# A change to a kernel

A Trainium2 kernel in raw Bass. Each change is traced through the code before it is run; then its result is given, and at the end why.

## The inputs

From the reference program:

~~~python
kernel_name = 'mk_decoder_postln_d2_seqx_r8_6ccbb5'
~~~

The reference program's inputs, by name, type and shape:

~~~text
x: float32 [4, 512, 128]
ctx_1024: float32 [4, 154, 128]
L0_attn_W_qkv: float32 [128, 384]
L0_attn_q_scale: float32 [128]
L0_attn_k_scale: float32 [128]
L0_attn_W_out: float32 [128, 128]
L0_xattn_Wq: float32 [128, 128]
L0_xattn_bq: float32 [128]
L0_xattn_Wk: float32 [128, 128]
L0_xattn_bk: float32 [128]
L0_xattn_Wv: float32 [128, 128]
L0_xattn_bv: float32 [128]
L0_xattn_Wo: float32 [128, 128]
L0_xattn_bo: float32 [128]
L0_ffn_gate_w: float32 [128, 8]
L0_ffn_gate_b: float32 [8]
L0_ffn_expert_w: float32 [8, 128, 128]
L0_ffn_expert_b: float32 [8, 128]
L1_attn_Wq: float32 [128, 128]
L1_attn_bq: float32 [128]
L1_attn_Wk: float32 [128, 128]
L1_attn_bk: float32 [128]
L1_attn_Wv: float32 [128, 128]
L1_attn_bv: float32 [128]
L1_attn_Wo: float32 [128, 128]
L1_attn_bo: float32 [128]
L1_xattn_Wq: float32 [128, 8, 128]
L1_xattn_Wkv: float32 [128, 8, 256]
L1_xattn_Wproj: float32 [8, 128, 128]
L1_xattn_b_proj: float32 [128]
L1_ffn_w_gate: int32 [384, 128]
L1_ffn_w_up: int32 [384, 128]
L1_ffn_w_down: int32 [128, 384]
~~~

## The kernel

This version passes the check below. Parts that the changes do not touch are left out, as marked.

~~~python
# ... lines 1 to 4 stand in the diff
BF16 = mybir.dt.bfloat16
I32 = mybir.dt.int32
ALU = mybir.AluOpType
ACT = mybir.ActivationFunctionType
AX = mybir.AxisListType
P = 128
B, S, D = 4, 512, 128
NB = S // P
H, HD = 16, 8
NQ = H // 4
C = 154
CR = C - P
CP = P + 32
XH = 8
E = 8
HID = 384
HC = HID // P
HEAD_SCALE = float(HD) ** -0.5
X_SCALE = float(D) ** -0.5
LN_EPS, QK_EPS = 1e-5, 1e-6
MASKED = -1e30
Q_PARTS = [0, 0, 0, 1, 1, 2]
K_PARTS = [0, 1, 2, 0, 1, 0]
# ... lines 28 to 33 stand in the diff
    "xk": (2,), "xv": (3,), "xq": (1,), "qkv": (0, 1, 2, 3), "qkT": (0, 1),
    "wT": (6, 7), "wM": (6, 7),
    "x2T": (5,), "gate": (6,), "gT": (5,), "mb": (6,), "ex": (6, 7),
    "x3T": (5,), "lk": (6,), "lq": (7,), "lv": (5,), "kp": (6,), "A": (7,), "KV": (5,),
    "lo": (6, 7), "G": (6, 7), "Vm": (6, 7), "Vr": (6, 7),
    "x4T": (5,), "XS": (6, 7), "PT": (5,), "PR": (5,), "XO": (6, 7), "XOT": (6,),
    "x5T": (5,), "hid": (6, 7), "down": (6,),
}
SELF_PIECES = []
for pair in (0, 2):
    SELF_PIECES += [[(0, pair, 3)], [(0, pair + 1, 3)],
                    [(0, pair, 2), (384, pair, 0)], [(0, pair + 1, 2), (384, pair + 1, 0)],
                    [(0, pair, 1), (256, pair + 1, 1)]]
SELF_T_PIECES = ([[(0, h, 0)] for h in range(4)]
                 + [[(0, h, 1), (384, h, 3)] for h in range(4)]
                 + [[(0, h, 2), (256, h + 1, 2)] for h in (0, 2)])
PV_PARTS = ((0,), (1, 3), (2,))
X_PIECES = [[(0, pair, q), (C, pair + 1, q)] for q in range(NB) for pair in (0, 2)]
PIECES = SELF_PIECES, X_PIECES
T_UNITS = len(SELF_T_PIECES), 5
AHEAD = 4
SETUP_TRANSPOSES = B + 3 * XH // 4 + 1 + 3
SETUP_PRODUCTS = 2 * XH // 4 + 1
def attention_steps(b, a):
    units, t_units = len(PIECES[a]), T_UNITS[a]
    for t in range(NQ + 2):
        for i in range(AHEAD):
            if t < NQ:
                yield b, "S", a, t, i
            if i == 1 and t >= 2:
                yield b, "PV", a, t - 2, 2
                yield b, "PV_out", a, t - 2
        for i in range(max(units - AHEAD, t_units)):
            if t < NQ and AHEAD + i < units:
                yield b, "S", a, t, AHEAD + i
            if 1 <= t <= NQ and i < t_units:
                yield b, "ST", a, t - 1, i
            if i == 3 and t >= 2:
                yield b, "cT", a, t - 2
# ... lines 73 to 142 left out
    for n, step in enumerate(context_steps(b)):
# ... lines 144 to 174 left out
    at = 0
    for i, step in enumerate(a):
# ... lines 177 to 179 left out
        at = upto
# ... lines 181 to 194 left out
    for step in steps:
# ... lines 196 to 198 left out
        if step[1] == "PV":
            if step[4] != 2:
                continue
            step = step[:4]
        n = turn.get(step[1], 0)
        turn[step[1]] = n + 1
        bank = banks[n % len(banks)]
        place[step] = bank, count[bank]
        count[bank] += 1
    return place
def build(nc, x, ctx_1024, L0_attn_W_qkv, L0_attn_q_scale, L0_attn_k_scale, L0_attn_W_out,
          L0_xattn_Wq, L0_xattn_bq, L0_xattn_Wk, L0_xattn_bk, L0_xattn_Wv, L0_xattn_bv,
          L0_xattn_Wo, L0_xattn_bo, L0_ffn_gate_w, L0_ffn_gate_b, L0_ffn_expert_w,
          L0_ffn_expert_b, L1_attn_Wq, L1_attn_bq, L1_attn_Wk, L1_attn_bk, L1_attn_Wv,
          L1_attn_bv, L1_attn_Wo, L1_attn_bo, L1_xattn_Wq, L1_xattn_Wkv, L1_xattn_Wproj,
          L1_xattn_b_proj, L1_ffn_w_gate, L1_ffn_w_up, L1_ffn_w_down, out):
    steps = list(schedule())
    place = plan(steps)
    with ExitStack() as stack:
        def sb(name, shape, dt=F32):
            return stack.enter_context(nc.sbuf_tensor(name, shape, dt))
        def sem(name):
            return stack.enter_context(nc.semaphore(name))
        psum = stack.enter_context(nc.psum_tensor("psum", [P, 8, 512], F32))
        bank_filled = [sem(f"bank_filled{n}") for n in range(8)]
        bank_drained = [sem(f"bank_drained{n}") for n in range(8)]
        def bank(key):
            return psum[:, place[key][0], :]
        def filled(eng, key):
            k, n = place[key]
            eng.wait_ge(bank_filled[k], n + 1)
            return psum[:, k, :]
        def drained(eng, key):
            k, n = place[key]
            eng.wait_ge(bank_drained[k], n + 1)
        def drains(ins, key):
            return ins.then_inc(bank_drained[place[key][0]], 1)
# ... lines 236 to 241 stand in the diff
        maskT = sb("maskT", [P, P], BF16)
        X0 = sb("X0", [P, 2, NB, D])
        X = {n: sb(name, [P, NB, D]) for n, name in ((1, "X1"), (2, "X2"), (3, "X35"), (4, "X4"))}
        X[5] = X[3]
        XB = [sb("XB_attn", [P, NB, D]), sb("XB_rest", [P, NB, D])]
        Y = [sb("Y_attn", [P, NB, D]), sb("Y_rest", [P, NB, D])]
        xT = {n: sb(name, [P, S]) for n, name in ((0, "xT01"), (2, "xT24"), (3, "xT35"))}
        xT |= {1: xT[0], 4: xT[2], 5: xT[3]}
        stats = [sb(f"stats{n}", [P, NB, 6]) for n in range(2)]
        moments = [sb(f"moments{n}", [P, NB, 2]) for n in range(2)]
        rstd = [sb(f"rstd{n}", [P, NB]) for n in range(2)]
        shift = [sb(f"shift{n}", [P, NB]) for n in range(2)]
        qkstats = sb("qkstats", [P, NB, 2, 6])
        qkmoments = sb("qkmoments", [P, NB, 2, 2])
        qkrstd = sb("qkrstd", [P, NB, 2])
        qkshift = sb("qkshift", [P, NB, 2])
        wqkv = sb("wqkv", [P, 3 * D])
        wqkv_p = sb("wqkv_p", [P, 3 * D])
        cols = sb("cols", [P, 16])
        COL = {n: i for i, n in enumerate(
            ("q_scale", "k_scale", "xbq", "xbk", "lbq", "lbk", "lbv", "bproj"))}
        QS, XBQ = 8, 9
        def col(i):
            i = COL.get(i, i)
            return cols[:, i:i + 1]
        wout = sb("wout", [P, D])
        Q6 = [sb(f"Q6_{n}", [P, H, S], BF16) for n in range(2)]
        K6 = [sb("K6_0", [P, H, S], BF16), sb("K6_1", [P, H, CP], BF16)]
        EX = sb("EX", [P, 10, 512])
        REST = sb("REST", [P, 8 * S])
        def within(t, at, n, m):
            return t[:, at:at + n * m].rearrange("p (n m) -> p n m", n=n)
        flat_ex = EX[:, :, :].rearrange("p u q -> p (u q)")
        qkf = within(flat_ex, 0, 2, S)
        rest = within(flat_ex, 2 * S, 2, S)
        qkn = within(flat_ex, 4 * S, 2, S).rearrange("p w (n d) -> p w n d", n=NB)
        lexp = within(REST, 0, 2, S)
        lpos = within(REST, 2 * S, 2, S)
        phi = within(REST, 4 * S, 2, S)
        kp = within(REST, 6 * S, NB, D)
        AT = within(REST, 7 * S, NB, P)
        XPT = within(REST, 0, XH, S // 2)
        XPR = within(REST, 4 * S, 2, S // 2)
        XE = within(REST, 5 * S, 8, C).rearrange("p (n h) c -> p n h c", n=2)
        htanh = within(REST, 0, HC, S)
        hT = within(REST, 3 * S, HC, S)
        xoT = xT[5]
        parts = sb("parts", [P, 2, 3, S], BF16)
        xparts = sb("xparts", [P, 2, 3, S], BF16)
        V = sb("V", [P, NB, H, 32])
        VX = sb("VX", [P, H, 32])
        VXR = sb("VXR", [P, NQ, P])
# ... lines 294 to 299 left out
        ctx = sb("ctx", [P, NB, H, HD])
        ctxT = sb("ctxT", [P, S])
        cx = sb("cx", [P, B, D])
        cxr = sb("cxr", [CR, B, D])
        cT = sb("cT", [P, B, CP])
        xwq = sb("xwq", [P, 2, D])
        xwk = sb("xwk", [P, 2, D])
        xwv = sb("xwv", [P, D])
        xwo = sb("xwo", [P, D])
        rows = sb("rows", [P, 4, D])
        BV, BO, LBO, LBV = range(4)
        gw = sb("gw", [P, E])
        gb = sb("gb", [P, E])
        ew = sb("ew", [P, E, D])
        eb = sb("eb", [NB * E, NB, D])
        gl = sb("gl", [P, NB, E])
        ge = sb("ge", [P, NB, E])
        gs = sb("gs", [P, NB])
        gr = sb("gr", [P, NB])
        gT = sb("gT", [NB * E, P])
        lw = sb("lw", [P, 4, D])
        lwT = sb("lwT", [P, 3, D])
        lwv = sb("lwv", [P, D])
        bvb = sb("bvb", [P, P])
        vaug = sb("vaug", [P, NB, D + 2])
        state = sb("state", [P, 3, D + 1])
        den = sb("den", [P, NB])
        aT = sb("aT", [P, XH, D])
        mv = sb("mv", [P, XH, D])
        VM = sb("VM", [P, XH, D])
        VR = sb("VR", [P, 2, D])
        GP = sb("GP", [P, XH * C + 2 * 4 * CP])
        G = GP[:, 0:XH * C].rearrange("p (h c) -> p h c", h=XH)
        XP = GP[:, XH * C:].rearrange("p (n c) -> p n c", n=2)
        nxmax = sb("nxmax", [P, 2, 4])
        xsum = sb("xsum", [P, 2, 4])
        xrs = sb("xrs", [P, 2, 4])
        fT = sb("fT", [P, 3, HID])
        raw = Q6[1][:, :, :].rearrange("p h t -> p (h t)").bitcast(F32)
        rq = raw[:, 0:XH * D].rearrange("p (h e) -> p h e", h=XH)
        rkv = raw[:, XH * D:3 * XH * D].rearrange("p (h e) -> p h e", h=XH)
        wp = raw[:, 3 * XH * D:4 * XH * D].rearrange("p (h e) -> p h e", h=XH)
        fi = xparts[:, :, :, :].rearrange("p a b t -> p (a b t)")[:, 0:6 * HID].bitcast(
# ... lines 343 to 354 stand in the diff
        ff_ready = sem("ff_ready")
        bvb_ready = sem("bvb_ready")
        eb_loaded = sem("eb_loaded")
        dve_step = sem("dve_step")
        pool_step = sem("pool_step")
        v_copied = sem("v_copied")
        qk_stats_ready = sem("qk_stats_ready")
        qk_rstd_ready = sem("qk_rstd_ready")
        qk_shift_ready = sem("qk_shift_ready")
        part0_ready = sem("part0_ready")
        parts_ready = [sem("parts_ready0"), sem("parts_ready1")]
        qk_placed = [sem("qk_placed0"), sem("qk_placed1")]
        mparts_ready = sem("mparts_ready")
        max_placed = [sem("max_placed0"), sem("max_placed1")]
        ex_used = sem("ex_used")
        stats_ready = [sem(f"stats_ready{n}") for n in range(6)]
        shift_ready = [sem(f"shift_ready{n}") for n in range(6)]
        rstd_ready = [sem(f"rstd_ready{n}") for n in range(6)]
        x_ready = [None] + [sem(f"x_ready{n}") for n in range(1, 7)]
        xb_ready = [sem("xb_ready0"), sem("xb_ready1")]
        gate_shifted = sem("gate_shifted")
        gate_exps = sem("gate_exps")
        gates_ready = sem("gates_ready")
        phi_clamped = sem("phi_clamped")
        phi_exps = sem("phi_exps")
        phi_ready = sem("phi_ready")
        vaug_ready = sem("vaug_ready")
        xmax_ready = sem("xmax_ready")
        xrs_ready = sem("xrs_ready")
        xp_ready = sem("xp_ready")
        pads_ready = sem("pads_ready")
        htanh_ready = sem("htanh_ready")
        q_cleared = sem("q_cleared")
        stored = sem("stored")
        N_EARLY, N_LATE = 16, 13
        QK_DMAS = len(Q_PARTS) + len(K_PARTS)
        block = stack.enter_context(nc.Block())
        @block.sync
        def _(sp):
# ... lines 394 to 397 left out
            def head_column(vec):
                return vec.rearrange("(h d) -> d h", d=HD)
            def load_x(b):
                sp.dma_start(X0[:, b % 2, :, :], x[b].rearrange("(n p) d -> p n d", p=P)
                             ).then_inc(x_loaded[b], 16)
            load_x(0)
            sp.dma_start(wqkv[:, :], L0_attn_W_qkv).then_inc(qkv_loaded, 16)
            sp.dma_start(col("q_scale"), head_column(L0_attn_q_scale),
                         allow_slow_non_contiguous=True).then_inc(qkv_loaded, 16)
            sp.dma_start(col("k_scale"), head_column(L0_attn_k_scale),
                         allow_slow_non_contiguous=True).then_inc(qkv_loaded, 16)
            early = [
                (wout[:, :], L0_attn_W_out),
                (cx[:, :, :], ctx_1024[:, 0:P, :].rearrange("b p d -> p b d")),
                (cxr[:, :, :], ctx_1024[:, P:C, :].rearrange("b p d -> p b d")),
                (xwq[:, 0, :], L0_xattn_Wq), (xwk[:, 0, :], L0_xattn_Wk),
                (xwv[:, :], L0_xattn_Wv), (xwo[:, :], L0_xattn_Wo),
                (rows[:, BV:BV + 1, :].rearrange("p o d -> p (o d)"), row(L0_xattn_bv)),
                (rows[:, BO:BO + 1, :].rearrange("p o d -> p (o d)"), row(L0_xattn_bo)),
                (rows[:, LBO:LBO + 1, :].rearrange("p o d -> p (o d)"), row(L1_attn_bo)),
                (col("xbq"), head_column(L0_xattn_bq)), (col("xbk"), head_column(L0_xattn_bk)),
                (col("lbq"), column(L1_attn_bq)), (col("lbk"), column(L1_attn_bk)),
                (col("lbv"), column(L1_attn_bv)), (col("bproj"), column(L1_xattn_b_proj)),
            ]
            assert len(early) == N_EARLY
            late = [
                (gw[:, :], L0_ffn_gate_w), (gb[:, :], row(L0_ffn_gate_b)),
                (ew[:, :, :], L0_ffn_expert_w.rearrange("e d f -> d e f")),
                (lw[:, 0, :], L1_attn_Wq), (lw[:, 1, :], L1_attn_Wk),
                (lw[:, 2, :], L1_attn_Wo), (lw[:, 3, :], L1_attn_Wv),
                (rq, L1_xattn_Wq), (rkv, L1_xattn_Wkv),
                (wp, L1_xattn_Wproj.rearrange("h e o -> e h o")),
                (fi[:, 0, :].rearrange("p (c d) -> p c d", c=HC),
                 L1_ffn_w_gate.rearrange("(c p) d -> p c d", p=P)),
                (fi[:, 1, :].rearrange("p (c d) -> p c d", c=HC),
                 L1_ffn_w_up.rearrange("(c p) d -> p c d", p=P)),
                (fi[:, 2, :], L1_ffn_w_down),
            ]
            assert len(late) == N_LATE
            for dst, src in early:
                sp.dma_start(dst, src, allow_slow_non_contiguous=True).then_inc(early_loaded, 16)
            for dst, src in late:
                sp.dma_start(dst, src).then_inc(late_loaded, 16)
# ... lines 441 to 449 stand in the diff
                    sp.dma_start(to[HD * s:HD * s + HD, :, 0:n],
                                 (xparts if a else parts)[:, w, part, 0:n]
                                 ).then_inc(qk_placed[a], 16)
            def mT(b, a, g):
                drained(sp, (b, "mT", a, g))
                for p in range(3):
                    sp.dma_start(
                        Q6[a][MAX_ROW + p:MAX_ROW + p + 1, 4 * g:4 * g + 4, :].rearrange(
                            "o h (n q) -> o (h n) q", q=P),
                        mrows[16 * p:16 * p + 16, g % 2, :]).then_inc(max_placed[a], 16)
            def moments_(b, n):
                if n == 0 and b + 2 < B:
                    drained(sp, (b, "out", 0))
                    load_x(b + 2)
            def norm(b, n):
                if n == 5:
                    sp.wait_ge(x_ready[6], NB * (b + 1))
                    sp.dma_start(out[b].rearrange("(n p) d -> p n d", p=P), XB[1][:, :, :]
# ... lines 468 to 474 stand in the diff
            load_x(1)
            work = {"qkT": lambda b, w: place_parts(0, b, w), "xk": lambda b: place_parts(1, b, 1),
                    "xq": lambda b: place_parts(1, b, 0), "mT": mT, "moments": moments_,
                    "norm": norm, "wT": wT}
            for b, what, *at in steps:
                if what in work:
                    work[what](b, *at)
            sp.wait_ge(stored, 16 * B)
        @block.gpsimd
        def _(pool):
            done = [0]
            def step(ins):
# ... lines 487 to 492 stand in the diff
                                         compare_op=ALU.is_equal, fill=0.0, base=0,
                                         channel_multiplier=1))
            nc.gpsimd.tensor_copy(identb[:, :], ident[:, :])
            step(nc.gpsimd.affine_select(out=causal[:, :], in_=ones[:, :], pattern=[[1, P]],
                                         compare_op=ALU.is_ge, fill=0.0, base=0,
                                         channel_multiplier=-1))
            nc.gpsimd.tensor_scalar(maskT[:, :], causal[:, :], -1.0, -MASKED, ALU.add, ALU.mult)
            step(nc.gpsimd.affine_select(out=bvb[:, :], in_=ones[:, :], pattern=[[-1, P]],
                                         compare_op=ALU.is_ge, fill=0.0, base=0,
# ... lines 502 to 517 stand in the diff
                nc.gpsimd.tensor_tensor(root, root, half, ALU.pow).then_inc(rooted, 1)
                step(nc.gpsimd.tensor_scalar(shift_, mom[..., 0], -1.0, None, ALU.mult))
                pool.wait_ge(rooted, n)
                nc.gpsimd.tensor_tensor(shift_, shift_, root, ALU.mult).then_inc(shifted, 1)
            def qk_norm(b):
# ... lines 523 to 528 stand in the diff
                      LN_EPS, stats_ready[n], rstd_ready[n], shift_ready[n], b + 1)
                if n in (0, 2):
                    if n == 0 and b == 0:
                        pool.wait_ge(early_loaded, 16 * N_EARLY)
                    if n == 2 and b:
                        pool.wait_ge(stored, 16 * b)
                    pool.wait_ge(x_ready[n + 1], NB * (b + 1))
                    bias = LBO if n else BO
                    nc.gpsimd.tensor_tensor(
                        XB[r][:, :, :], X[n + 1][:, :, :],
                        rows[:, bias:bias + 1, :].to_broadcast([P, NB, D]), ALU.add
                    ).then_inc(xb_ready[r], 1)
            def wM(b, n):
                if n == SETUP_PRODUCTS - 1:
                    k, m = place[(b, "wM", n)]
                    pool.wait_ge(bank_filled[k], m + 1)
                    nc.gpsimd.memset(XP, 0.0).then_inc(pads_ready, 1)
            def sums(b, u):
                pool.wait_ge(xrs_ready, 2 * NB * b + u + 1)
                if u >= 2 or b:
                    k, n = place[(b, "PR", u - 2) if u >= 2 else (b - 1, "PR", 2 * NB + u - 2)]
                    pool.wait_ge(bank_filled[k], n + 1)
                for at, c0, c1 in ((0, 0, P), (4 * P, P, C)):
                    n = P if c0 == 0 else CP - P
                    last = nc.gpsimd.tensor_tensor(
                        XP[:, u % 2, at:at + 4 * n].rearrange(
                            "p (h c) -> p h c", h=4)[:, :, 0:c1 - c0],
                        XE[:, u % 2, :, c0:c1],
                        xrs[:, u % 2, :].rearrange("p (h o) -> p h o", o=1).to_broadcast(
                            [P, 4, c1 - c0]), ALU.mult)
                last.then_inc(xp_ready, 1)
            work = {"norm": norm, "qk_norm": qk_norm, "wM": wM, "sums": sums}
            for b, what, *at in steps:
                if what in work:
                    work[what](b, *at)
        @block.tensor
        def _(pe):
# ... lines 566 to 604 left out
            def scores(b, a, g, u):
                if g == u == 0:
                    if b == a == 0:
                        pe.wait_ge(zeros_ready, 1)
                    pe.wait_ge(qk_placed[a], 16 * QK_DMAS * (b + 1))
                key = (b, "S", a, g, u)
                to = fill(key)
                for at, h, q in PIECES[a][u]:
                    n = C if a else P * (q + 1)
                    last = mm(to[:, at:at + n], Q6[a][0:SPLIT_ROWS, 4 * g + h, P * q:P * q + P],
                              K6[a][0:SPLIT_ROWS, 4 * g + h, 0:n], start=True, stop=bool(a))
# ... lines 616 to 619 left out
            def scores_T(b, a, g, u):
# ... lines 621 to 624 left out
                if a and u == 4:
                    for h in range(4):
                        last = mm(to[32 * h:32 * h + 32, :], K6[1][:, 4 * g + h, P:CP],
                                  Q6[1][:, 4 * g + h, :], start=True, stop=True)
                elif a:
                    last = mm(to, K6[1][:, 4 * g + u, 0:P], Q6[1][:, 4 * g + u, :],
                              start=True, stop=True)
                else:
                    for at, h, k in SELF_T_PIECES[u]:
                        n = S - P * k
                        mm(to[:, at:at + n], K6[0][:, 4 * g + h, P * k:P * k + P],
                           Q6[0][:, 4 * g + h, P * k:S], start=True, stop=False)
# ... lines 637 to 639 left out
            def values(b, a, g, part):
# ... lines 641 to 644 left out
                if a:
# ... lines 646 to 652 left out
                    fills_(mm(to, VXR[:, g, :], EX[:, at + 4, :], start=False, stop=True,
                              skip_group_check=True), key)
                    return
                drained(pe, (b, "ST", 0, g, (3, 7, 9)[part]))
                for k in PV_PARTS[part]:
                    for h in range(4):
                        n = S - P * k
                        u, at = [(u, at) for u, pieces in enumerate(SELF_T_PIECES)
                                 for at, hh, kk in pieces if (hh, kk) == (h, k)][0]
                        last = mm(to[32 * h:32 * h + 32, P * k:S], V[:, k, 4 * g + h, :],
                                  EX[:, u, at:at + n], start=part == 0, stop=part == 2)
                if part == 2:
                    fills_(last, key)
                else:
                    last.then_inc(ex_used, 1)
            def max_T(b, a, g):
                key = (b, "mT", a, g)
                to = fill(key)
                pe.wait_ge(mparts_ready, NQ * (2 * b + a) + g + 1)
                fills_(nc.tensor.transpose(to[0:48, 0:64].bitcast(BF16),
                                           mparts[:, g % 2, :, :].rearrange("p a b -> p (a b)"),
                                           identb[:, :]), key)
            def products_T(b, a, g):
                drained(pe, (b, "PV", a, g))
                transposes((b, "cT", a, g), [(P * n, pvraw[:, P * n:P * n + P])
                                             for n in range(NB)])
            def ctx_T(b, a):
                drained(pe, (b, "cT", a, NQ - 1))
                to_features((b, "ctxT", a), ctx[:, :, :, :].rearrange("p n h d -> p n (h d)"))
            def out_product(b, a):
                drained(pe, (b, "ctxT", a))
                if b == a == 0:
                    pe.wait_ge(early_loaded, 16 * N_EARLY)
                key = (b, "out", a)
                to = fill(key)
                for n in range(NB):
                    last = mm(to[:, P * n:P * n + P], ctxT[:, P * n:P * n + P],
                              (xwo if a else wout)[:, :])
                fills_(last, key)
            def setup_T(b, n):
# ... lines 693 to 698 stand in the diff
                if n == B:
                    pe.wait_ge(late_loaded, 16 * N_LATE)
                n -= B
                if n < 6:
                    h, src = 4 * (n // 3), (rq, rkv[:, :, 0:D], rkv[:, :, D:2 * D])[n % 3]
                    transposes(key, [(P * i, src[:, h + i, :]) for i in range(4)])
                elif n == 6:
                    transposes(key, [(P * i, lw[:, i, :]) for i in range(3)])
                else:
                    pe.wait_ge(ff_ready, 1)
                    transposes(key, [(P * c, ff[n - 7][:, P * c:P * c + P]) for c in range(HC)])
            def setup_products(b, n):
                if n == 0:
                    for i in range(SETUP_TRANSPOSES):
                        drained(pe, (b, "wT", i))
                key = (b, "wM", n)
                to = fill(key)
                if n == 4:
                    mm(to[:, 0:P], lw[:, 3, :], lwT[:, 2, :])
                    last = mm(to[:, P:2 * P], bvb[:, :], lwT[:, 2, :])
                for i in range(4 if n < 4 else 0):
                    h = 4 * (n // 2) + i
                    last = (mm(to[:, P * i:P * i + P], whT[1][:, h, :], whT[0][:, h, :])
                            if n % 2 == 0 else
                            mm(to[:, P * i:P * i + P], whT[2][:, h, :], wp[:, h, :]))
                fills_(last, key)
            def cross_k(b):
                if b == 0:
                    pe.wait_ge(x0_weights_ready, 1)
                    for n in range(B):
                        drained(pe, (0, "wT", n))
                key = (b, "xk")
                fills_(mm(fill(key)[:, 0:C], xwk[:, 1, :], cT[:, b, 0:C]), key)
            def cross_v(b):
                key = (b, "xv")
                to = fill(key)
                mm(to[:, 0:P], cT[:, b, 0:P], xwv[:, :])
                for j in range(4):
                    last = mm(to[32 * j:32 * j + 32, P:2 * P], cT[:, b, P:CP], xwv[:, :])
# ... lines 738 to 742 left out
            def context_keys(b, n):
# ... lines 744 to 748 left out
                for i in range(2):
                    last = mm(to[:, C * i:C * i + C], aT[:, 2 * n + i, :], cT[:, b, 0:C])
                fills_(last, key)
            def context_values(b, n):
                key = (b, "Vm", n)
                fills_(mm(fill(key), cT[:, b, 0:P],
                          mv[:, 4 * n:4 * n + 4, :].rearrange("p h o -> p (h o)")), key)
            def context_rest(b):
                key = (b, "Vr")
                to = fill(key)
                for g in range(2):
                    for j in range(4):
                        last = mm(to[32 * j:32 * j + 32, P * g:P * g + P], cT[:, b, P:CP],
# ... lines 762 to 780 left out
            def expert_biases(b):
# ... lines 782 to 786 left out
                for n in range(NB):
                    last = mm(to[:, P * n:P * n + P], gT[:, :], eb[:, n, :])
# ... lines 789 to 811 left out
            def linear_states(b):
# ... lines 813 to 816 left out
                for n in range(NB - 1):
                    last = mm(to[:, (D + 1) * n:(D + 1) * (n + 1)], kp[:, n, :],
                              vaug[:, n, 0:D + 1])
                fills_(last, key)
            def linear_out(b, i):
# ... lines 822 to 825 left out
                for n in (2 * i, 2 * i + 1):
                    at = (D + 1) * (n % 2)
                    last = mm(to[:, at:at + D + 1], AT[:, n, :], vaug[:, n, 0:D + 1],
# ... lines 829 to 848 left out
            def cross_out(b, half):
# ... lines 850 to 857 left out
                to = fill(key)[:, 0:S // 2]
# ... lines 859 to 883 left out
            work = {"qkv": qkv, "qkT": qkT, "S": scores, "ST": scores_T, "PV": values,
                    "mT": max_T, "cT": products_T, "ctxT": ctx_T, "out": out_product,
# ... lines 886 to 898 left out
        def _(act):
# ... lines 900 to 905 left out
            def qkv(b, n):
                src = filled(act, (b, "qkv", n))
                copy(V[:, n, :, 0:HD], src[:, 2 * D:3 * D].rearrange("p (h d) -> p h d", d=HD)
                     ).then_inc(v_copied, 1)
            def qkT(b, w):
# ... lines 911 to 917 left out
                nc.scalar.activation(parts[:, w, 0, :], src, ACT.Copy, scale=scale
                                     ).then_inc(part0_ready, 1)
            def cross_split(b, w):
                key = (b, ("xq", "xk")[w])
                n = (S, C)[w]
# ... lines 923 to 932 left out
                act.wait_ge(qk_shift_ready, b + 1)
                for n in ACT_BLOCKS:
                    key = (b, "qkv", n)
                    for w in range(2):
                        last = nc.scalar.activation(
                            qkn[:, w, n, :], bank(key)[:, D * w:D * w + D], ACT.Identity,
                            bias=qkshift[:, n, w:w + 1], scale=qkrstd[:, n, w:w + 1])
                    drains(last, key)
            def norm(b, n):
                r = int(n >= 2)
                dst = XB[1] if n == 5 else X[n + 1]
                act.wait_ge(shift_ready[n], b + 1)
                for i in ACT_BLOCKS:
                    nc.scalar.activation(dst[:, i, :], Y[r][:, i, :], ACT.Identity,
                                         bias=shift[r][:, i:i + 1], scale=rstd[r][:, i:i + 1]
                                         ).then_inc(x_ready[n + 1], 1)
            def exponentials(b, a, g, u):
                key = (b, "ST", a, g, u)
                src = filled(act, key)
                if a == 0 and g == 0:
                    if u == 0 and b:
                        filled(act, (b - 1, "PV", 1, NQ - 1))
                elif a == 0 and u in (0, 4):
                    act.wait_ge(ex_used, 2 * (NQ * b + g - 1) + (1 if u == 0 else 2))
                elif a == 0 and u == 8:
                    filled(act, (b, "PV", 0, g - 1))
                elif a and u == 0 and g != 1:
                    filled(act, (b, "PV", 1, g - 2) if g else (b, "PV", 0, NQ - 1))
                slot = 5 * (g % 2) + u if a else u
                drains(nc.scalar.activation(EX[:, slot, :], src, ACT.Exp), key)
            def max_T(b, a, g):
                key = (b, "mT", a, g)
                src = filled(act, key)
                if g >= 2:
                    act.wait_ge(max_placed[a], 48 * (NQ * b + g - 1))
                drains(copy(mrows[:, g % 2, :], src[0:48, 0:64].bitcast(BF16)), key)
            def setup_T(b, n):
# ... lines 970 to 976 stand in the diff
                    move(flat(whT[w][:, h:h + 4, :]), key)
                elif n == B + 6:
                    move(flat(lwT[:, :, :]), key, 3 * D)
                else:
                    move(fT[:, n - B - 7, :], key, HID)
            def setup_products(b, n):
                key = (b, "wM", n)
                if n < 4:
                    drains(nc.scalar.activation(
                        flat((aT, mv)[n % 2][:, 4 * (n // 2):4 * (n // 2) + 4, :]),
                        filled(act, key), ACT.Copy, scale=1.0 if n % 2 else X_SCALE), key)
                else:
                    src = filled(act, key)
                    copy(lwv[:, :], src[:, 0:D])
                    drains(copy(rows[:, LBV, :], src[:, D:2 * D]), key)
            def gate_exps_(b):
                act.wait_ge(gate_shifted, b + 1)
                nc.scalar.activation(ge[:, :, :], gl[:, :, :], ACT.Exp).then_inc(gate_exps, 1)
            def phi_(b, w):
                act.wait_ge(phi_clamped, 2 * b + 2 - w)
                nc.scalar.activation(lexp[:, w, :], lexp[:, w, :], ACT.Exp).then_inc(phi_exps, 1)
            def cross_exps(b, i):
                u = i // 2
                act.wait_ge(xmax_ready, 4 * NB * b + i + 1)
                if i % 2 == 0 and u >= 2:
                    act.wait_ge(xp_ready, 2 * NB * b + u - 1)
                key = (b, "XS", i)
                src = filled(act, key)
                for j in range(2):
                    h = 2 * (i % 2) + j
                    last = nc.scalar.activation(
                        XE[:, u % 2, h, :], src[:, C * j:C * j + C], ACT.Exp,
                        bias=nxmax[:, u % 2, h:h + 1],
                        accum_out=xsum[:, u % 2, h:h + 1])
                drains(last, key)
            def cross_T(b, u):
                key = (b, "PT", u)
                g, at = u % 2, P * (u // 2 % 2)
                src = filled(act, key).rearrange("p (h q) -> p h q", h=4)
                if u == NB:
                    filled(act, (b, "XO", 0))
                drains(copy(XPT[:, 4 * g:4 * g + 4, at:at + P], src), key)
            def cross_rest_T(b, u):
                g, at = u % 2, P * (u // 2 % 2)
                move(XPR[:, g, at:at + P], (b, "PR", u), P)
            def cross_out(b, half):
                key = (b, "XO", half)
                src = filled(act, key)[:, 0:S // 2]
                drains(nc.scalar.activation(xoT[:, S // 2 * half:S // 2 * (half + 1)], src,
                                            ACT.Identity, bias=col("bproj")), key)
            def hidden(b, i):
                if i % 2 == 0:
                    src = filled(act, (b, "hid", i))
                    nc.scalar.activation(htanh[:, i // 2, :], src, ACT.Tanh, scale=0.5
                                         ).then_inc(htanh_ready, 1)
            work = {"qkv": qkv, "qk_norm": qk_norm, "norm": norm, "qkT": qkT,
                    "xk": lambda b: cross_split(b, 1), "xq": lambda b: cross_split(b, 0), "ST": exponentials, "mT": max_T,
                    "PV_out": lambda b, a, g: move(pvraw[:, :], (b, "PV", a, g)),
                    "ctxT": lambda b, a: move(ctxT[:, :], (b, "ctxT", a)),
                    "wT": setup_T, "wM": setup_products,
                    "G": lambda b, n: move(flat(G[:, 2 * n:2 * n + 2, :]), (b, "G", n), 2 * C),
                    "Vm": lambda b, n: move(flat(VM[:, 4 * n:4 * n + 4, :]), (b, "Vm", n)),
                    "Vr": lambda b: move(flat(VR[:, :, :]), (b, "Vr"), 2 * D),
                    "gate_exps": gate_exps_,
                    "gT": lambda b: move(gT[:, :], (b, "gT"), P, NB * E), "phi": phi_,
                    "kp": lambda b: move(flat(kp), (b, "kp")), "XS": cross_exps,
# ... lines 1043 to 1048 stand in the diff
                    work[what](b, *at)
        @block.vector
        def _(dve):
            vec = nc.vector
            done = [0]
            def step(ins):
                ins.then_inc(dve_step, 1)
                done[0] += 1
            def now():
                dve.wait_ge(dve_step, done[0])
            def flat(t):
                return t.rearrange("p n d -> p (n d)")
            def qk_moments(b):
                for n in range(NB):
                    src = filled(dve, (b, "qkv", n))
                    dve.wait_ge(v_copied, NB * b + n + 1)
                    for w in range(2):
                        last = vec.bn_stats(qkstats[:, n, w, :], src[:, D * w:D * w + D])
                step(last)
                now()
                for n in range(NB):
                    for w in range(2):
                        last = vec.bn_aggr(qkmoments[:, n, w, :], qkstats[:, n, w, :])
                last.then_inc(qk_stats_ready, 1)
            def qk_norm(b):
                dve.wait_ge(qk_rstd_ready, b + 1)
                for n in DVE_BLOCKS:
                    key = (b, "qkv", n)
                    for w in range(2):
                        last = vec.tensor_scalar(
                            qkn[:, w, n, :], bank(key)[:, D * w:D * w + D],
                            qkmoments[:, n, w, 0:1], qkrstd[:, n, w:w + 1],
                            ALU.subtract, ALU.mult)
                    drains(last, key)
            def split(left, three, ready):
                step(vec.tensor_copy(three[:, 1, :], left))
                now()
# ... lines 1086 to 1095 left out
            def cross_split(b, w):
                n = (S, C)[w]
# ... lines 1098 to 1102 left out
            def maxima(b, a, g, u):
                key = (b, "S", a, g, u)
# ... lines 1105 to 1131 left out
            def divided(b, a, g):
                key = (b, "cT", a, g)
                src = filled(dve, key).rearrange("p (n h d) -> p n h d", n=NB, h=4)
                step(vec.reciprocal(rsum[:, :, :], src[:, :, :, HD]))
                now()
                drains(vec.tensor_tensor(
                    ctx[:, :, 4 * g:4 * g + 4, :], src[:, :, :, 0:HD],
                    rsum[:, :, :].rearrange("p n (h o) -> p n h o", o=1).to_broadcast(
                        [P, NB, 4, HD]), ALU.mult), key)
# ... lines 1141 to 1173 left out
            def setup_T(b, n):
                if n == SETUP_TRANSPOSES - 4:
# ... lines 1176 to 1179 left out
                    vec.tensor_copy(bvb[:, :], col("lbv").to_broadcast([P, P])
                                    ).then_inc(ff_ready, 1)
            def clear_q(b):
                filled(dve, (b, "wM", SETUP_PRODUCTS - 1))
                vec.memset(raw, 0.0).then_inc(q_cleared, 1)
            def cross_v(b):
                key = (b, "xv")
                src = filled(dve, key)
                for j in range(4):
                    at = slice(32 * j, 32 * j + CR)
                    vec.tensor_tensor(
                        VXR[at, :, 32 * j:32 * j + HD],
# ... lines 1192 to 1194 left out
                drains(vec.tensor_tensor(VX[:, :, 0:HD],
                                         src[:, 0:P].rearrange("p (h d) -> p h d", d=HD),
                                         rows[:, BV, :].rearrange("p (h d) -> p h d", d=HD),
                                         ALU.add), key)
            def over(t):
                return t[:, :].rearrange("p (n o) -> p n o", o=1).to_broadcast([P, NB, E])
            def gate_logits(b):
                key = (b, "gate")
                src = filled(dve, key)[:, 0:NB * E].rearrange("p (n e) -> p n e", n=NB)
                bias = gb[:, :].rearrange("p (o e) -> p o e", o=1).to_broadcast([P, NB, E])
# ... lines 1205 to 1261 left out
            def linear_v(b):
                key = (b, "lv")
                src = filled(dve, key).rearrange("p (n d) -> p n d", n=NB)
                drains(vec.tensor_tensor(vaug[:, :, 0:D], src,
                                         rows[:, LBV:LBV + 1, :].to_broadcast([P, NB, D]),
                                         ALU.add), key)
            def linear_mask(b):
                key = (b, "A")
                src = filled(dve, key).rearrange("p (n d) -> p n d", n=NB)
                drains(vec.tensor_tensor(
                    AT, src, causal[:, :].rearrange("p (o q) -> p o q", o=1).to_broadcast(
# ... lines 1273 to 1315 left out
            def by_feature(w):
                return w.rearrange("p (h d) -> p d h", d=HD)
            def by_head(w):
                return w.rearrange("p (d h) -> p d h", d=HD)
# ... lines 1320 to 1326 left out
            vec.memset(V[:, :, :, HD:32], 0.0)
            step(vec.memset(VX[:, :, HD:32], 0.0))
            now()
            vec.memset(V[:, :, :, HD:HD + 1], 1.0)
            vec.memset(VX[:, :, HD:HD + 1], 1.0)
# ... lines 1332 to 1337 left out
            work = {"qk_moments": qk_moments, "qk_norm": qk_norm, "qkT": qkT,
                    "xk": lambda b: cross_split(b, 1), "xq": lambda b: cross_split(b, 0),
                    "xv": cross_v, "S": maxima, "cT": divided, "moments": moments_,
# ... lines 1341 to 1356 left out
def kernel(**inputs):
    import numpy as np
    import concourse.bacc as bacc
    from concourse.bass_utils import run_bass_kernel_spmd
    nc = bacc.Bacc("TRN2", target_bir_lowering=False, num_devices=1)
    arrays, args = {}, []
    for name in _INS:
        a = np.ascontiguousarray(inputs[name])
# ... lines 1365 to 1367 left out
    out = nc.dram_tensor("out", (B, S, D), F32, kind="ExternalOutput").ap()
    build(nc, *args, out)
    return run_bass_kernel_spmd(nc, [arrays], core_ids=[0]).results[0]["out"]
~~~

## The check

Each version is built for the chip and then run in the instruction-level simulator with its race detector on. The run must end, and the outputs must be finite and agree with the reference within bounds. A version can fail by a data race, a semaphore race, a deadlock, NaN or inf, wrong values, a read of memory that it has not written, or a refusal by the build. The simulator fills memory that was never written with NaN and refuses most reads of bytes that still belong to an earlier tile. The race detector takes semaphore waits and drains, with what follows from them, as order. Queue order serves between TensorE's matmuls and transposes, except in the row-tile case below; on another engine it does not order a compute instruction's write after an earlier compute instruction's read, whatever the distance. It also counts as data races, when nothing orders them, two engines on one PSUM bank and 32-partition quadrant, reads included; two matmuls from different row tiles of one tiling mode into one bank and quadrant; and two Pool instructions in which different Q7 cores both read or both write the same 16 partitions, the cores being counted from each operand's start partition. A wait on an engine's compute instruction covers its earlier compute instructions. Most reads of SBUF or PSUM bytes last written under another tensor's name are refused, padding included.

## Change 1, to the kernel above

~~~diff
--- before.py
+++ after.py
@@ -1,4 +1,5 @@
 from contextlib import ExitStack
+import numpy as np
 import concourse.bass as bass
 from concourse import mybir
 F32 = mybir.dt.float32
@@ -28,6 +29,7 @@
 SPLIT_ROWS = 96
 MAX_ROW = 96
 DVE_BLOCKS, ACT_BLOCKS = (0, 1), (2, 3)
+TWO_ONES = float(np.array([0x3F803F80], np.uint32).view(np.float32)[0])
 BANKS = {
     "S": (0, 1), "ST": (2, 3), "PV": (4,),
     "mT": (5,), "cT": (5,), "ctxT": (5,), "out": (4,), "x0T": (4,), "x1T": (4,),
@@ -236,6 +238,7 @@
         ident = sb("ident", [P, P])
         identb = sb("identb", [P, P], BF16)
         power = sb("power", [P, 8])
+        zero = sb("zero", [P, 1])
         ones = sb("ones", [P, P])
         causal = sb("causal", [P, P])
         maskS = sb("maskS", [P, P], BF16)
@@ -343,12 +346,17 @@
             I32).rearrange("p (w h) -> p w h", w=3)
         whT = [within(GP, 0, XH, D), within(GP, XH * D, XH, D), VM]
         ff = [t[:, :, :].rearrange("p n d -> p (n d)")[:, 0:HID] for t in (X[3], X[4], XB[1])]
+        def words(t):
+            return t.rearrange("p h t -> p (h t)").bitcast(F32)
         x_loaded = [sem(f"x_loaded{b}") for b in range(B)]
         qkv_loaded = sem("qkv_loaded")
         early_loaded = sem("early_loaded")
         late_loaded = sem("late_loaded")
+        zero_ready = sem("zero_ready")
         consts_ready = sem("consts_ready")
         zeros_ready = sem("zeros_ready")
+        key_zeros_ready = sem("key_zeros_ready")
+        late_zeros_ready = sem("late_zeros_ready")
         wqkv_ready = sem("wqkv_ready")
         x0_weights_ready = sem("x0_weights_ready")
         bias_cols_ready = sem("bias_cols_ready")
@@ -441,9 +449,10 @@
             def place_parts(a, b, w):
                 sp.wait_ge(parts_ready[a], 2 * b + 1 + (w if a == 0 else 1 - w))
                 if b == 0:
-                    sp.wait_ge(zeros_ready, 1)
-                    if a == 1 and w == 0:
-                        sp.wait_ge(q_cleared, 1)
+                    if w == 0:
+                        sp.wait_ge(q_cleared if a else zeros_ready, 1)
+                    else:
+                        sp.wait_ge(late_zeros_ready if a else key_zeros_ready, 1)
                 n = C if a and w else S
                 to = (Q6, K6)[w][a]
                 for s, part in enumerate((Q_PARTS, K_PARTS)[w]):
@@ -468,7 +477,7 @@
                                  ).then_inc(stored, 16)
             def wT(b, n):
                 if n == 0:
-                    sp.wait_ge(zeros_ready, 1)
+                    sp.wait_ge(late_zeros_ready, 1)
                     for m in range(NB):
                         sp.dma_start(eb[E * m:E * m + E, m, :], L0_ffn_expert_b
                                      ).then_inc(eb_loaded, 16)
@@ -487,6 +496,7 @@
                 ins.then_inc(pool_step, 1)
                 done[0] += 1
                 pool.wait_ge(pool_step, done[0])
+            nc.gpsimd.memset(zero[:, :], 0.0).then_inc(zero_ready, 1)
             nc.gpsimd.memset(power[:, :], -0.5)
             step(nc.gpsimd.memset(ones[:, :], 1.0))
             step(nc.gpsimd.affine_select(out=ident[:, :], in_=ones[:, :], pattern=[[-1, P]],
@@ -502,16 +512,19 @@
                                          channel_multiplier=1))
             nc.gpsimd.tensor_scalar(maskS[:, :], bvb[:, :], -1.0, -MASKED, ALU.add, ALU.mult
                                     ).then_inc(consts_ready, 1)
-            for t in (Q6[0], K6[0], K6[1]):
-                step(nc.gpsimd.memset(t[:, :, :].rearrange("p h t -> p (h t)").bitcast(F32), 0.0))
-            for t in (K6[0], K6[1]):
-                step(nc.gpsimd.memset(t[MAX_ROW:MAX_ROW + 3, :, :], 1.0))
-            step(nc.gpsimd.memset(VXR[:, :, :], 0.0))
-            for j in range(4):
-                step(nc.gpsimd.memset(VXR[32 * j:32 * j + CR, :, 32 * j + HD:32 * j + HD + 1], 1.0))
-            step(nc.gpsimd.memset(eb[:, :, :], 0.0))
-            nc.gpsimd.memset(cT[:, :, :], 0.0)
-            nc.gpsimd.memset(vaug[:, :, :], 1.0).then_inc(zeros_ready, 1)
+            step(nc.gpsimd.memset(words(Q6[0][:, :, :]), 0.0))
+            nc.gpsimd.memset(words(K6[0][MAX_ROW:P, :, :]), TWO_ONES).then_inc(zeros_ready, 1)
+            pool.wait_ge(zeros_ready, 1)
+            def late_zeros():
+                step(nc.gpsimd.memset(cT[:, :, :], 0.0))
+                step(nc.gpsimd.memset(eb[:, :, :], 0.0))
+                step(nc.gpsimd.memset(words(K6[1][0:MAX_ROW, :, :]), 0.0))
+                step(nc.gpsimd.memset(words(K6[1][MAX_ROW:P, :, :]), TWO_ONES))
+                step(nc.gpsimd.memset(VXR[:, :, :], 0.0))
+                for j in range(4):
+                    step(nc.gpsimd.memset(
+                        VXR[32 * j:32 * j + CR, :, 32 * j + HD:32 * j + HD + 1], 1.0))
+                nc.gpsimd.memset(vaug[:, :, :], 1.0).then_inc(late_zeros_ready, 1)
             def roots(mom, root, half, shift_, eps, ready, rooted, shifted, n):
                 pool.wait_ge(ready, n)
                 step(nc.gpsimd.tensor_scalar(root, mom[..., 1], eps, None, ALU.add))
@@ -523,6 +536,8 @@
                 roots(qkmoments[:, :, :, :], qkrstd[:, :, :],
                       power[:, :].rearrange("p (n w) -> p n w", n=NB), qkshift[:, :, :],
                       QK_EPS, qk_stats_ready, qk_rstd_ready, qk_shift_ready, b + 1)
+                if b == 0:
+                    late_zeros()
             def norm(b, n):
                 r = int(n >= 2)
                 roots(moments[r][:, :, :], rstd[r][:, :], power[:, 0:NB], shift[r][:, :],
@@ -693,6 +708,7 @@
                 key = (b, "wT", n)
                 if n == 0:
                     pe.wait_ge(early_loaded, 16 * N_EARLY)
+                    pe.wait_ge(late_zeros_ready, 1)
                 if n < B:
                     transposes(key, [(0, cx[:, n, :]), (P, cxr[:, n, :])])
                     return
@@ -970,7 +986,7 @@
                 key = (b, "wT", n)
                 if n < B:
                     if n == 0:
-                        act.wait_ge(zeros_ready, 1)
+                        act.wait_ge(late_zeros_ready, 1)
                     drains(copy(cT[:, n, 0:C], filled(act, key)[:, 0:C]), key)
                 elif n < B + 6:
                     h, w = 4 * ((n - B) // 3), (n - B) % 3
@@ -1043,6 +1059,11 @@
                     "PT": cross_T, "PR": cross_rest_T, "XO": cross_out, "hid": hidden}
             work |= {f"x{n}T": lambda b, n: move(xT[n][:, :], (b, f"x{n}T", n))
                      for n in range(6)}
+            act.wait_ge(zero_ready, 1)
+            nc.scalar.activation(
+                words(K6[0][0:MAX_ROW, :, :]),
+                zero[0:MAX_ROW, :].to_broadcast([MAX_ROW, H * S // 2]),
+                ACT.Copy).then_inc(key_zeros_ready, 1)
             act.wait_ge(consts_ready, 1)
             for b, what, *at in steps:
                 if what in work:
~~~

### Trace

1. The diff, hunk by hunk.
   - `import numpy as np`, and `TWO_ONES`, the fp32 with bits 0x3F803F80.
   - New SBUF tensor `zero` [P, 1].
   - New helper `words` (flatten and bitcast to F32), and semaphores `zero_ready`, `key_zeros_ready`, `late_zeros_ready`.
   - SP `place_parts`: at b = 0 the waits are chosen by a and w.
   - SP `wT`: the `eb` loads wait on `late_zeros_ready`.
   - Pool preamble: a memset of `zero`, then only `Q6[0]` and rows 96..127 of `K6[0]`. The rest moves into `late_zeros()`.
   - Pool `qk_norm`: calls `late_zeros()` at b = 0.
   - PE `setup_T` n = 0: an added wait. ACT `setup_T` n = 0: the wait changes semaphore.
   - ACT preamble: it writes zeros to `K6[0][0:96]`.

2. Is `TWO_ONES` two bf16 ones? Bits 0x3F80 are bf16 1.0, twice in the word. As fp32 it is a normal number just above 1, so `float(...)` and the fp32 immediate keep the bits. `words(K6[0][MAX_ROW:P, :, :])` has 16*512/2 = 4096 words on 32 partitions; `K6[1]` has 16*160/2 = 1280. All row lengths are even and 4-byte aligned. Closed.

3. The fill now sets rows 96..127 to one, where the removed loop set 96..98. Do rows 99..127 add to the product? `scores` contracts `0:SPLIT_ROWS` = 0..95 and never sees them. `scores_T` contracts all 128 rows: `K6[0][:, 4 * g + h, ...]` against `Q6[0][:, ...]`. Rows 99..127 of `Q6[0]` are zero from `step(nc.gpsimd.memset(words(Q6[0][:, :, :]), 0.0))`. The part DMAs write rows 0..47, since 6 slots of HD = 8, and `mT` writes rows 96..98. One times zero adds nothing.
   For a = 1, `clear_q` sets `raw` to zero over 4*8*128 = 4096 words, which is all of `Q6[1]`. The product there is zero too.

4. The ACT write: `words(K6[0][0:MAX_ROW, :, :])` is [96, 4096], and the input is `zero[0:MAX_ROW, :].to_broadcast([96, 4096])`, as H * S // 2 = 4096. Both are fp32 in SBUF starting at partition 0. The Trainium skill's ScalarE page gives a free limit of 64K in SBUF, so 4096 is legal. The broadcast is a zero step in the free dimension, the form `col("lbv").to_broadcast([P, P])` also has. `zero` is written by the first printed Pool memset, which increments `zero_ready`, and ACT waits on it. No unwritten byte is read.

5. Do ACT and Pool collide on `K6[0]`? Pool writes partitions 96..127 and ACT writes 0..95, so the bytes are disjoint. The DMA into `K6[0]` for w = 1 waits `key_zeros_ready` >= 1; the DMA into `Q6[0]` for w = 0 waits `zeros_ready` >= 1.
   PE reads rows 48..95 of `K6[0]`, which only ACT wrote. It waits `qk_placed[0]` >= 16 * 12 = 192. All 12 DMAs must complete, six of them issued after SP saw `key_zeros_ready`, so the ACT write is ordered. Rows 96..127 are covered by PE's own `zeros_ready` wait at the first `scores`.

6. Pool cores: the check counts cores from the operand's start partition. The memset from partition 96 puts core 0 on 96..111, where core 6 wrote before. The Trainium skill states that consecutive Pool instructions are no barrier between the Q7 cores. The `Q6[0]` memset is in `step`, which waits for completion and covers `maskS` before it. After the partition-96 memset comes `pool.wait_ge(zeros_ready, 1)`.
   In `late_zeros`, the shift product of `roots` and the `cT` memset both start at partition 0. `K6[1][0:96]` is stepped before `K6[1][96:128]`, and that is stepped before `VXR`. Each of the four `VXR` ones (start 32j, 26 rows) is stepped. The final `vaug` memset starts at 0, as do the following `roots`. Every change of start partition has a wait on each side.

7. Consumers of the moved zeros.
   - `cT`: ACT waits `late_zeros_ready` before its first copy into `cT[:, n, 0:C]`. PE reads the pad columns 154..159 in `cross_v`, after its own wait in `setup_T`.
   - `eb`: SP waits in `wT` n = 0 before loading rows.
   - `K6[1]`: for a = 1, w = 1, SP waits `late_zeros_ready`. Rows 96..127 are read by PE after its `setup_T` wait.
   - `VXR` and `vaug`: DVE writes them in `cross_v` and `linear_v` after `filled`. Does DVE see the Pool write? PE's `xv` product uses `cT`, prepared by `wT`, and PE waited at `wT` n = 0. The bank increment carries that order to DVE.
   - `Q6[1]`: w = 0 now waits only `q_cleared`; the removed `zeros_ready` wait guarded no write to `Q6[1]`, which the removed Pool loop did not fill.

8. Deadlock: `late_zeros` itself waits only on its own steps, but it starts after `qk_norm(0)` on Pool. That needs `qk_stats_ready`, so DVE `qk_moments`, so PE `qkv(0)` and ACT `v_copied`. PE and ACT now block at `wT` 0 on it. If `wT` 0 stood before `qkv(0)` in the steps, a cycle would close.
   The schedule lines 73 to 194 are left out, so that order is not printed. The printed evidence gives it no support: `wT` uses banks 6 and 7 apart from `qkv` (0..3), it waits for all 16 early loads queued behind x and `wqkv`, and it serves `xk`, `xv` and the layers after. Pool `wM` comes after `wT` on its data, so it adds nothing unless the same order is reversed.
   On SP, the initial x and `wqkv` loads precede every step, so blocking at `wT` does not starve `qkv(0)`.
   ACT's preamble needs only Pool's preamble, which waits on nothing outside itself.

9. Semaphore values: `zero_ready`, `key_zeros_ready` and `late_zeros_ready` each get one increment and are waited at 1. `zeros_ready` still gets exactly one, so any unseen wait at 1 is met. An unseen reader of a moved buffer that relied on `zeros_ready` alone cannot be judged from here; the printed readers are ordered by step 7. Space grows by one [P, 1] tensor, so no sum is due.

10. No printed line gives a fault. The riskiest new access is the ACT zeroing of `K6[0][0:96]`, closed by `key_zeros_ready` before the K DMAs and by PE's wait for 192. The largest remainder is the position of `wT` 0 relative to `qkv(0)`, which would show as a deadlock. The forecast is a pass.

Verdict before the run: it passes the check (chance of passing: 85 in 100).

### Result

The version passed the check.

## Why change 1 passed

A near version failed with a data race:

~~~text
RaceCondition: Serialization hazard (Pool instruction with Q7 core 6 writing SBUF partitions 96-111 then Pool instruction with Q7 core 0 writing SBUF partitions 96-111): the earlier instruction is Pool instruction #15 and engine Pool is only synchronized with Pool instructions through #13 when the current instruction issues; two Q7 cores both reading, or both writing, the same 16 SBUF partitions at the same time can corrupt data and hang the Pool engine (seen on trn2 hardware). Make the Pool engine wait for the earlier instruction's completion before it issues the current one.
Earlier instruction:
I-363 :  PL Memset out=[dt.float32@Q6_0_set:[[4096, 128], [1, 4096]]] mode=Const constant=0 
[cut]
~~~

From that version to this one:

~~~diff
--- before.py
+++ after.py
@@ -513,15 +513,16 @@
             nc.gpsimd.tensor_scalar(maskS[:, :], bvb[:, :], -1.0, -MASKED, ALU.add, ALU.mult
                                     ).then_inc(consts_ready, 1)
-            nc.gpsimd.memset(words(Q6[0][:, :, :]), 0.0)
+            step(nc.gpsimd.memset(words(Q6[0][:, :, :]), 0.0))
             nc.gpsimd.memset(words(K6[0][MAX_ROW:P, :, :]), TWO_ONES).then_inc(zeros_ready, 1)
+            pool.wait_ge(zeros_ready, 1)
             def late_zeros():
-                nc.gpsimd.memset(cT[:, :, :], 0.0)
-                nc.gpsimd.memset(eb[:, :, :], 0.0)
-                nc.gpsimd.memset(words(K6[1][0:MAX_ROW, :, :]), 0.0)
-                nc.gpsimd.memset(words(K6[1][MAX_ROW:P, :, :]), TWO_ONES)
+                step(nc.gpsimd.memset(cT[:, :, :], 0.0))
+                step(nc.gpsimd.memset(eb[:, :, :], 0.0))
+                step(nc.gpsimd.memset(words(K6[1][0:MAX_ROW, :, :]), 0.0))
+                step(nc.gpsimd.memset(words(K6[1][MAX_ROW:P, :, :]), TWO_ONES))
                 step(nc.gpsimd.memset(VXR[:, :, :], 0.0))
                 for j in range(4):
-                    nc.gpsimd.memset(VXR[32 * j:32 * j + CR, :, 32 * j + HD:32 * j + HD + 1],
-                                     1.0)
+                    step(nc.gpsimd.memset(
+                        VXR[32 * j:32 * j + CR, :, 32 * j + HD:32 * j + HD + 1], 1.0))
                 nc.gpsimd.memset(vaug[:, :, :], 1.0).then_inc(late_zeros_ready, 1)
             def roots(mom, root, half, shift_, eps, ready, rooted, shifted, n):
~~~

The place most likely to break is the Pool fill that starts at partition 96. The memset of `Q6[0]` starts at 0, so its core 6 writes partitions 96-111. The next memset, `words(K6[0][MAX_ROW:P, :, :])`, starts at 96, so its core 0 writes those same partitions. That the tensors differ does not help, because the rule, which the message states, goes by partitions and cores.

The near version lacked `step` on the `Q6[0]` memset. Its message names I-363, the memset of `Q6_0`, as Pool instruction #15 with Pool synchronized only through #13. The second instruction's text is cut, but the `K6[0]` memset fits it: it is the next on Pool and starts at 96, which puts core 0 on 96-111. Here `step` makes Pool wait for completion first, `pool.wait_ge(zeros_ready, 1)` guards the way back to partition 0, and each start change in `late_zeros` is stepped. The kernel before the change had `step` on the matching memsets, except that of `cT`.

The split of `K6[0]` also holds: ACT fills rows 0..95, SP waits `key_zeros_ready` before the key DMAs, and PE waits `qk_placed[0]` for 192. Rows 99..127 now hold ones in K, but meet zeros in Q, so `scores_T` is unchanged.

On a chip. No chip run of this version is shown, and a pass in the simulator leaves that open.

The trace in hindsight. The forecast was right. Step 6 decided it: it counted core 0 on 96..111 against core 6 of the earlier memset and found the wait on each side, which is the pair of cores in the near version's message.

Step 8 is false in "lines 73 to 194 are left out": four lines of that range are printed, among them `for n, step in enumerate(context_steps(b)):` and `at = upto`. The order of `wT` and `qkv` is still not printed, so its dismissal of a deadlock rested on left-out lines. The pass settles that doubt, and step 9's doubt about unseen readers of the moved buffers, for the simulator only.

To carry over. When Pool fills are split so that one starts at a partition other than 0, count the Q7 cores from each operand's start and look for a completion wait or an explicit drain between any two of them in which different cores write the same 16 partitions, even if the tensors differ.
